# A change to a kernel

A Trainium2 kernel in raw Bass for eight cores. Each change is traced through the code before it is run; then its result is given, and at the end why.

## The inputs

From the reference program:

~~~python
kernel_name = 'mk_seq_preln_d1_jaxref_4096_3ba95e'
def setup_inputs(seed: int = 0):
    np.random.seed(seed)
    _w = jnp.asarray
    def _L0_attn_setup():
        import jax, jax.numpy as jnp
        import numpy as np
        B, S, H = (1, 2048, 4096)
        NH = 32
        Q_LORA, KV_LORA = (1536, 512)
        QK_NOPE, QK_ROPE = (128, 64)
        Q_HEAD = QK_NOPE + QK_ROPE
        V_HEAD = 128
        key = jax.random.key(seed)
        ks = jax.random.split(key, 12)
        def lin(k, out_d, in_d):
            s = 1.0 / np.sqrt(in_d)
            return jax.random.uniform(k, (out_d, in_d), jnp.float32, -s, s)
        return {'hidden_size': jax.random.normal(ks[0], (B, S, H), jnp.float32), 'Wq_c': lin(ks[1], Q_LORA, H), 'bq_c': jnp.zeros((Q_LORA,), jnp.float32), 'Wq_up': lin(ks[2], NH * Q_HEAD, Q_LORA), 'bq_up': jnp.zeros((NH * Q_HEAD,), jnp.float32), 'Wkv_c': lin(ks[3], KV_LORA + QK_ROPE, H), 'bkv_c': jnp.zeros((KV_LORA + QK_ROPE,), jnp.float32), 'Wkv_up': lin(ks[4], NH * (QK_NOPE + V_HEAD), KV_LORA), 'bkv_up': jnp.zeros((NH * (QK_NOPE + V_HEAD),), jnp.float32), 'Wo': lin(ks[5], H, V_HEAD), 'bo': jnp.zeros((H,), jnp.float32)}
    _L0_attn_in = _L0_attn_setup()
    def _L0_ffn_setup():
        import jax, jax.numpy as jnp
        import numpy as np
        B_, S, D_IN, D_OUT = (4, 2048, 4096, 4096)
        N, RANK, ALPHA = (8, 16, 32)
        SCALE = ALPHA / RANK
        key = jax.random.key(seed)
        kx, ka, kb, kw, kbias = jax.random.split(key, 5)
        x = jax.random.normal(kx, (B_, S, D_IN), dtype=jnp.float32)
        lora_A = jax.random.normal(ka, (N, RANK, D_IN), dtype=jnp.float32) * (1.0 / np.sqrt(D_IN))
        lora_B = jax.random.normal(kb, (N, D_OUT, RANK), dtype=jnp.float32) * (1.0 / np.sqrt(RANK))
        W = jax.random.normal(kw, (D_OUT, D_IN), dtype=jnp.float32) * (1.0 / np.sqrt(D_IN))
        bias = jax.random.normal(kbias, (D_OUT,), dtype=jnp.float32) * 0.01
        lora_weights = jnp.full((N,), 1.0 / N, dtype=jnp.float32)
        return {'x': x, 'lora_A': lora_A, 'lora_B': lora_B, 'W': W, 'bias': bias, 'lora_weights': lora_weights}
    _L0_ffn_in = _L0_ffn_setup()
    _d = {
        "L0_attn_hidden_size": _L0_attn_in["hidden_size"],
        "L0_attn_Wq_c": _L0_attn_in["Wq_c"],
        "L0_attn_bq_c": _L0_attn_in["bq_c"],
        "L0_attn_Wq_up": _L0_attn_in["Wq_up"],
        "L0_attn_bq_up": _L0_attn_in["bq_up"],
        "L0_attn_Wkv_c": _L0_attn_in["Wkv_c"],
        "L0_attn_bkv_c": _L0_attn_in["bkv_c"],
        "L0_attn_Wkv_up": _L0_attn_in["Wkv_up"],
        "L0_attn_bkv_up": _L0_attn_in["bkv_up"],
        "L0_attn_Wo": _L0_attn_in["Wo"],
        "L0_attn_bo": _L0_attn_in["bo"],
        "L0_ffn_lora_A": _L0_ffn_in["lora_A"],
        "L0_ffn_lora_B": _L0_ffn_in["lora_B"],
        "L0_ffn_W": _L0_ffn_in["W"],
        "L0_ffn_bias": _L0_ffn_in["bias"],
        "L0_ffn_lora_weights": _L0_ffn_in["lora_weights"],
    }
    _x0 = _d["L0_attn_hidden_size"]
    _d["L0_attn_hidden_size"] = jax.random.normal(jax.random.fold_in(jax.random.key(seed), 1), (1, 8192, 4096), dtype=_x0.dtype)
    del _x0
    return _d
~~~

## The kernel

This version passes the check below. Parts that the changes do not touch are left out, as marked.

~~~python
import math
import numpy as np
import concourse.bass as bass
import concourse.mybir as mybir
from concourse.bass_utils import run_bass_kernel_spmd
from contextlib import ExitStack
F32 = mybir.dt.float32
BF16 = mybir.dt.bfloat16
AF = mybir.ActivationFunctionType
ALU = mybir.AluOpType
AX = mybir.AxisListType
NCORE = 8
S = 8192
D = 4096
TOK = 1024
NPAIR = 16
NH = 32
NST = 32
QL = 1536
QH = 192
NOPE = 128
VH = 128
ISQ = 1.0 / math.sqrt(QH)
EPS = 1e-5
NTB = 16
FORDER = (4, 0, 1, 2, 3)
ST_SUM1 = 2
ST_SUM0 = 18
ST_NEGC = 24
ST_Q = (3, 5, 7, 11, 13, 15)
def build_nc():
    nc = bass.Bass("TRN2", target_bir_lowering=False)
    d_xT = nc.dram_tensor("xT_til", [NTB, 128, 32 * 512], F32, kind="ExternalInput")
    d_wqc = nc.dram_tensor("wqc_til", [4, 128, 32 * 384], F32, kind="ExternalInput")
    d_bqc = nc.dram_tensor("bqc_t", [128, 12], F32, kind="ExternalInput")
    d_wqup = nc.dram_tensor("wqup_til", [128, NPAIR, 12 * 384], F32, kind="ExternalInput")
    d_bqup = nc.dram_tensor("bqup_t", [128, 48], F32, kind="ExternalInput")
    d_wkvc = nc.dram_tensor("wkvc_til", [128, 32 * 576], F32, kind="ExternalInput")
    d_bkvc = nc.dram_tensor("bkvc_t", [128, 5], F32, kind="ExternalInput")
    d_wkK = nc.dram_tensor("wkK_til", [128, NH, 4 * 128], F32, kind="ExternalInput")
    d_bkK = nc.dram_tensor("bkupK_t", [128, 32], F32, kind="ExternalInput")
    d_wkV = nc.dram_tensor("wkV_til", [128, NH, 4 * 128], F32, kind="ExternalInput")
    d_bkV = nc.dram_tensor("bkvV_cols", [128, 32], F32, kind="ExternalInput")
    d_woT = nc.dram_tensor("woT", [VH, D], F32, kind="ExternalInput")
    d_bo = nc.dram_tensor("bo_t", [128, 32], F32, kind="ExternalInput")
    d_wfT = nc.dram_tensor("wffn_til", [32, 128, 32 * 128], F32, kind="ExternalInput")
    d_fb = nc.dram_tensor("ffnb_t", [128, 32], F32, kind="ExternalInput")
    d_laT = nc.dram_tensor("loraA_til", [128, 32 * 128], F32, kind="ExternalInput")
    d_lbT = nc.dram_tensor("loraBT", [128, D], F32, kind="ExternalInput")
    d_lw = nc.dram_tensor("lwrep", [128, 1], F32, kind="ExternalInput")
    d_ones = nc.dram_tensor("ones_row", [1, 128], F32, kind="ExternalInput")
    d_qcF = nc.dram_tensor("qcF_dram", [2, 128, 12 * 512], BF16)
    d_out = nc.dram_tensor("outT_c", [D, TOK], F32, kind="ExternalOutput")
    with ExitStack() as ctx:
        E = ctx.enter_context
        def sb(name, shape, dt=F32):
            return E(nc.sbuf_tensor(name, shape, dt))
        def sem(name):
            return E(nc.semaphore(name))
# ... lines 60 to 67 left out
        sb_bvsum = sb("sb_bvsum", [128, 1])
        sb_invd = sb("sb_invd", [128, 128])
        sb_neg1 = sb("sb_neg1", [128, 1], BF16)
        sb_nws = sb("sb_nws", [128, 5])
        sb_nwq = sb("sb_nwq", [128, 12])
        sb_invd_bf = sb("sb_invd_bf", [128, 128], BF16)
        sb_bo = sb("sb_bo", [128, 32])
# ... lines 75 to 86 left out
        AR_N = 51456
        OS_BASE = AR_N - 1536
        arena = sb("arena", [128, AR_N])
        class Carver:
            def __init__(self, base=0, limit=AR_N):
                self.off = base
                self.limit = limit
            def take(self, nfree, dtype):
                ef32 = nfree if dtype == F32 else (nfree + 1) // 2
                ef32 = (ef32 + 15) & ~15
                assert self.off + ef32 <= self.limit
                ap = arena[:, self.off:self.off + ef32]
                self.off += ef32
                if dtype == BF16:
                    ap = ap.bitcast(BF16)[:, 0:nfree]
                return ap
        ps = E(nc.psum_tensor("ps", [128, 4096], F32))
        def bank(b):
            return ps[:, b * 512:(b + 1) * 512]
        B = Carver()
        b_kvn = [B.take(S, BF16) for _ in range(4)]
        b_rope = B.take(S // 2, BF16)
        AB = B.off
        A = Carver(AB)
        a_w = A.take(32 * 578, BF16).rearrange("p (c f) -> p c f", c=32)
        a_x0 = A.off
        a_x = [A.take(8 * 512, BF16).rearrange("p (c f) -> p c f", c=8) for _ in range(8)]
        a_sq = [A.take(1024, F32) for _ in range(2)]
        a_acc = A.take(1024, F32)
        a_m = [A.take(512, F32) for _ in range(2)]
        a_rs = [A.take(512, F32) for _ in range(2)]
# ... lines 118 to 120 left out
        def a_wq(buf, dc):
            o = 2048 + 3072 * buf + (dc % 8) * 384
            return b_kvn[dc // 8][:, o:o + 384]
        B = Carver(a_x0, a_x0 + 4 * 2048)
# ... lines 125 to 130 left out
        B = Carver(AB, a_x0)
# ... lines 132 to 134 left out
        B = Carver(a_x0 + 4 * 2048, OS_BASE)
# ... lines 136 to 144 left out
        C = Carver(0, 16384)
# ... lines 146 to 148 left out
        C = Carver(AB, AB + 4096)
        c_wf = [C.take(32 * 128, BF16).rearrange("p (c f) -> p c f", c=32) for _ in range(2)]
        C = Carver(a_x0, a_x0 + 3072 + 2304)
        c_xE = [C.take(TOK, F32) for _ in range(3)]
        c_woT = C.take(D, BF16)
        C = Carver(a_x0 + 8192, a_x0 + 8192 + 4096)
        c_xV = [C.take(TOK, F32) for _ in range(4)]
        C = Carver(a_x0 + 8192, a_x0 + 8192 + 4096)
        c_wf += [C.take(32 * 128, BF16).rearrange("p (c f) -> p c f", c=32) for _ in range(2)]
        C = Carver(16384, AB)
        c_lb = C.take(D, BF16)
        C = Carver(AB + 4096, a_x0)
        c_x2b = [C.take(TOK, BF16) for _ in range(8)]
        C = Carver(a_x0 + 3072 + 2304, a_x0 + 8192)
        c_m = C.take(TOK, F32)
        c_rs = C.take(TOK, F32)
        C = Carver(a_x0 + 8192 + 4096, OS_BASE)
# ... lines 166 to 173 left out
        def c_xT(i):
            return c_xV[i] if i < 4 else c_xE[i - 4] if i < 7 else c_ring[(i - 7) % 6]
        s_const = sem("s_const")
        s_xc = [sem(f"s_xc{i}") for i in range(8)]
# ... lines 178 to 194 left out
        nws_mm = sem("nws_mm")
        nws_ev = sem("nws_ev")
        sq_rdy = sem("sq_rdy")
        sq_add = sem("sq_add")
        row_cp = sem("row_cp")
        sb_mm = sem("sb_mm")
        eq_mm = sem("eq_mm")
        m_cp = sem("m_cp")
        nm2 = sem("nm2")
        var_r = sem("var_r")
        std_r = sem("std_r")
        rs_r = sem("rs_r")
        x_rd = sem("x_rd")
        ev1 = sem("ev1")
        ev2 = sem("ev2")
# ... lines 210 to 263 left out
        ff_b = sem("ff_b")
        fr_ev = sem("fr_ev")
        fo = sem("fo")
        def ev_kv(tb, k):
            return (tb * 5 if tb < 2 else 24 + tb * 5) + k + 1
        def ev_q(j):
            return 10 + j + 1
        def xc(tb, c):
            n = tb * 4 + c
            return n % 8, 16 * (n // 8 + 1)
        def wait_phase_a(e):
            e.wait_ge(ev_fin, ev_kv(NTB - 1, 4))
            e.wait_ge(kv_mm, 5 * NTB)
            e.wait_ge(rope_lo, NTB)
            for i in range(2):
                e.wait_ge(s_rdup[i], 16 * NTB // 2)
            for i in range(2):
                e.wait_ge(s_qcst[i], 16 * 12)
        def wait_phase_b(e):
            e.wait_ge(os_bf, 1)
            e.wait_ge(pv_mm, NH * NST)
            e.wait_ge(p_exp, NH * NST * 2)
            e.wait_ge(up_ev, NH * 32)
        def wait_block_14(e):
            e.wait_ge(kv_mm, 5 * 15)
            e.wait_ge(sq_add, 16 * 15)
        def qev(p, g):
            return 8 * p + 4 * (g // 3) + (1, 2, 4)[g % 3]
        def up_bank(u):
            return bank(u % 4) if u < 32 else bank(6)
# ... lines 294 to 303 left out
        def wait_bank8(e, use):
            i = order8.index(use)
            if i == 0:
                return
            last = order8[i - 1]
            if last[0] == "q":
                e.wait_ge(q_ev, qev(last[1], last[2]))
            elif last[0] == "negc":
                e.wait_ge(negc, last[1] + 1)
            else:
                e.wait_ge(rcp, last[1] + 1)
# ... lines 315 to 319 left out
            def dup_rope(tb):
                y.wait_ge(ev_fin, ev_kv(tb, 0))
                y.dma_start(out=b_rope[64:128, tb * 256:tb * 256 + 256], in_=a_rst[tb % 2][0:64, :]).then_inc(s_rdup[tb % 2], 16)
# ... lines 323 to 331 left out
            def load_qch(p, half):
                y.dma_start(out=b_qch, in_=bass.AP(d_qcF, half * (128 * 12 * 512),
                                                   [[12 * 512, 128], [512, 12], [1, 512]])).then_inc(s_qch[half], 16)
            def dup_q_rope(p, half):
                y.wait_ge(q_ev, qev(p, 3 * half + 2))
                cols = slice(half * 512, half * 512 + 512)
                q0, q1 = b_Qr[2 * p % 3], b_Qr[(2 * p + 1) % 3]
                y.dma_start(out=q0[64:128, cols], in_=q0[0:64, cols]).then_inc(s_qdup, 16)
                y.dma_start(out=q1[0:64, cols], in_=q1[64:128, cols]).then_inc(s_qdup, 16)
# ... lines 341 to 353 left out
            def load_xT(i):
                slot = i if i < 7 else 7 + (i - 7) % 6
                y.dma_start(out=c_xT(i).rearrange("p (a b) -> p a b", a=2),
                            in_=bass.AP(d_xT, (i % 32) * 512, [[32 * 512, 128], [128 * 32 * 512, 2], [1, 512]])
                            ).then_inc(s_xT[slot], 16)
# ... lines 359 to 371 left out
        def gpsimd_prog(g):
            g.memset(a_w[:, :, 576:577], 1.0).then_inc(w1_set, 1)
            def load_x(n):
                g.dma_start(out=a_x[n % 8].rearrange("p c f -> p (c f)"),
                            in_=bass.AP(d_xT, (n // 4) * (128 * 32 * 512) + (n % 4) * 4096, [[32 * 512, 128], [1, 4096]])
                            ).then_inc(s_xc[n % 8], 16)
            def load_wq(pas):
                for l in range(4):
                    o = 2048 + 3072 * (pas % 2)
                    g.dma_start(out=b_kvn[l][:, o:o + 3072],
                                in_=bass.AP(d_wqc, pas * (128 * 32 * 384) + l * 3072, [[32 * 384, 128], [1, 3072]])
                                ).then_inc(s_wqc[pas % 2], 16)
# ... lines 384 to 403 left out
            def load_wk(h):
                g.dma_start(out=b_wkK[h % 2], in_=bass.AP(d_wkK, h * 512, [[NH * 512, 128], [128, 4], [1, 128]])).then_inc(s_wkK[h % 2], 16)
                g.dma_start(out=b_wkV[h % 2], in_=bass.AP(d_wkV, h * 512, [[NH * 512, 128], [128, 4], [1, 128]])).then_inc(s_wkV[h % 2], 16)
            def load_wqup(p):
                g.dma_start(out=b_wqup, in_=bass.AP(d_wqup, p * (12 * 384), [[NPAIR * 12 * 384, 128], [384, 12], [1, 384]])).then_inc(s_wqup, 16)
# ... lines 409 to 412 left out
            for h in range(NH):
# ... lines 414 to 419 left out
                if h % 2 == 0:
                    g.wait_ge(q_max, h // 2 + 1)
                    g.tensor_reduce(sb_qm[:, :], sb_qmax[:, :], AX.C, ALU.max).then_inc(g_q, 1)
                g.wait_ge(k_max, h + 1)
                g.tensor_reduce(sb_km[:, :], sb_kmax[:, :], AX.C, ALU.max).then_inc(g_k, 1)
                if h % 2 == 0 and h // 2 + 1 < NPAIR:
                    g.wait_ge(q_mm, 6 * (h // 2 + 1))
                    load_wqup(h // 2 + 1)
            def load_wf(o):
                g.dma_start(out=c_wf[o % 4].rearrange("p c f -> p (c f)"),
                            in_=bass.AP(d_wfT, o * (128 * 32 * 128), [[32 * 128, 128], [1, 32 * 128]])).then_inc(s_wf[o % 4], 16)
# ... lines 431 to 443 left out
                g.wait_ge(nw_mm, o - 2)
                load_wf(o)
        def scalar_prog(s):
            def squares(tb, c):
                slot, val = xc(tb, c)
                s.wait_ge(s_xc[slot], val)
                for d in range(4):
                    i = c * 4 + d
                    if i >= 2:
                        s.wait_ge(sq_add, tb * 16 + max(i - 2, 1))
                    elif tb > 0:
                        s.wait_ge(sq_add, (tb - 1) * 16 + 14 + i)
                    s.activation(a_sq[i % 2], a_x[slot][:, 2 * d:2 * d + 2, :].rearrange("p c f -> p (c f)"),
                                 AF.Square).then_inc(sq_rdy, 1)
            def copy_row(tb):
                s.wait_ge(kv_mm, tb * 5 + 1)
                if tb >= 2:
                    s.wait_ge(ev1, ev_kv(tb - 2, 4) if tb >= 4 else ev_q(23))
                s.copy(a_m[tb % 2][64:65, :], bank(4)[64:65, :]).then_inc(row_cp, 1)
            def copy_mean(tb):
                s.wait_ge(sb_mm, tb + 1)
                s.copy(a_m[tb % 2], bank(5)).then_inc(m_cp, 1)
            def root_rs(tb):
                s.wait_ge(var_r, tb + 1)
                s.activation(a_rs[tb % 2], a_rs[tb % 2], AF.Sqrt).then_inc(std_r, 1)
            def finish_kv(tb, k):
                f = FORDER[k]
                n = ev_kv(tb, k)
                s.wait_ge(ev2, n)
                cols = slice(tb * 512, tb * 512 + 512)
                if f == 4:
                    t = a_t[(n - 1) % 2][0:64, :].rearrange("p (j e k) -> p j e k", e=2, k=128)
                    s.activation(b_rope[0:64, tb * 256:tb * 256 + 256].rearrange("p (j k) -> p j k", k=128), t[:, :, 0, :],
                                 AF.Identity, bias=sb_bkvc[0:64, 4:5]).then_inc(rope_lo, 1)
                    if tb >= 2:
                        s.wait_ge(s_rdup[tb % 2], 16 * (tb // 2))
                    s.activation(a_rst[tb % 2][0:64, :].rearrange("p (j k) -> p j k", k=128), t[:, :, 1, :],
                                 AF.Identity, bias=sb_bkvc[0:64, 4:5]).then_inc(ev_fin, 1)
                else:
                    s.activation(b_kvn[f][:, cols], a_t[(n - 1) % 2], AF.Identity,
                                 bias=sb_bkvc[:, f:f + 1]).then_inc(ev_fin, 1)
            def finish_q(j):
                n = ev_q(j)
                fg = (j // 6) * 3 + j % 3
                s.wait_ge(ev2, n)
                if j >= 2:
                    s.wait_ge(s_qcst[j % 2], 16 * (j // 2))
                s.activation(a_qcst[j % 2], a_t[(n - 1) % 2], AF.Identity, bias=sb_bqc[:, fg:fg + 1]).then_inc(ev_fin, 1)
            s.wait_ge(s_const, 16 * 9)
            for c in range(4):
                squares(0, c)
            for tb in range(NTB):
                ahead = tb != 1 and tb < NTB - 1
                copy_row(tb)
                if ahead:
                    squares(tb + 1, 0)
                copy_mean(tb)
                root_rs(tb)
                if ahead:
                    squares(tb + 1, 1)
                finish_kv(tb, 0)
                finish_kv(tb, 1)
                if ahead:
                    squares(tb + 1, 2)
                finish_kv(tb, 2)
                finish_kv(tb, 3)
                if ahead:
                    squares(tb + 1, 3)
                finish_kv(tb, 4)
                if tb == 1:
                    for j in range(24):
                        finish_q(j)
                    for c in range(4):
                        squares(2, c)
            wait_phase_a(s)
            def evict_up(u):
                h, i = u // 32, u % 32
                s.wait_ge(up_mm, u + 1)
                if i < 16:
                    if i == 0 and h >= 2:
                        s.wait_ge(sc_mm, 2 * NST * (h - 1))
                    s.activation(b_K[h % 2][:, i * 512:i * 512 + 512], up_bank(u), AF.Identity,
                                 bias=sb_bkK[:, h:h + 1]).then_inc(up_ev, 1)
                else:
                    if i == 16 and h >= 2:
                        s.wait_ge(pv_mm, NST * (h - 1))
                    s.copy(b_V[h % 2][:, (i - 16) * 512:(i - 16) * 512 + 512], up_bank(u)).then_inc(up_ev, 1)
            for u in range(32):
                evict_up(u)
# ... lines 533 to 546 left out
            for dc in range(32):
                s.wait_ge(x2_ev, dc + 1)
                if dc >= 2:
                    s.wait_ge(sq2_add, max(dc - 2, 1))
                s.activation(c_sq[dc % 2], c_x2b[dc], AF.Square).then_inc(sq2_rdy, 1)
            s.wait_ge(mean_mm, 1)
            s.copy(c_m, ps[:, 0:1024]).then_inc(m2_cp, 1)
            s.wait_ge(var2, 1)
            s.activation(c_rs, c_rs, AF.Sqrt).then_inc(std2, 1)
# ... lines 556 to 559 left out
        def vector_prog(v):
            v.wait_ge(s_const, 16 * 9)
            v.tensor_scalar(sb_coef[:, :], sb_lw[:, :], scalar1=2.0, scalar2=None, op0=ALU.mult).then_inc(v_coef, 1)
            v.reduce_sum(sb_bvsum[:, :], sb_bkV[:, :], AX.X).then_inc(v_bvsum, 1)
            v.memset(sb_invd[:, :], 1.0 / D).then_inc(a_set, 1)
            v.memset(sb_neg1[:, :], -1.0).then_inc(a_set, 1)
            v.memset(sb_onef[:, :], 1.0).then_inc(a_set, 1)
            v.memset(sb_invd_bf[:, :], 1.0 / D).then_inc(a_set, 1)
            v.tensor_tensor(sb_bres[:, :], sb_bo[:, :], sb_fb[:, :], ALU.add).then_inc(bres, 1)
            def add_squares(tb, c):
                for i in range(c * 4, c * 4 + 4):
                    if i == 0:
                        continue
                    v.wait_ge(sq_rdy, tb * 16 + i + 1)
                    if i == 1:
                        if tb > 0:
                            v.wait_ge(eq_mm, tb)
                        v.tensor_tensor(a_acc, a_sq[0], a_sq[1], ALU.add).then_inc(sq_add, 1)
                    else:
                        v.wait_ge(sq_add, tb * 16 + i - 1)
                        v.tensor_tensor(a_acc, a_acc, a_sq[i % 2], ALU.add).then_inc(sq_add, 1)
                if c == 3:
                    v.wait_ge(sq_add, tb * 16 + 15)
                    v.tensor_tensor(a_acc[:, 0:512], a_acc[:, 0:512], a_acc[:, 512:1024], ALU.add).then_inc(sq_add, 1)
            def scales(tb):
                m, rs = a_m[tb % 2], a_rs[tb % 2]
                v.wait_ge(m_cp, tb + 1)
                if tb >= 2:
                    v.wait_ge(ev2, ev_kv(tb - 2, 4) if tb >= 4 else ev_q(23))
                v.scalar_tensor_tensor(rs, m, -1.0, m, op0=ALU.mult, op1=ALU.mult).then_inc(nm2, 1)
                v.wait_ge(nm2, tb + 1)
                v.wait_ge(eq_mm, tb + 1)
                v.scalar_tensor_tensor(rs, bank(6), EPS, rs, op0=ALU.add, op1=ALU.add).then_inc(var_r, 1)
                v.wait_ge(std_r, tb + 1)
                v.reciprocal(rs, rs).then_inc(rs_r, 1)
            def evict(n, rows, bk, nws, tb):
                t = a_t[(n - 1) % 2][0:rows, :]
                if n > 2:
                    v.wait_ge(ev_fin, n - 2)
                v.wait_ge(rs_r, tb + 1)
                v.scalar_tensor_tensor(t, a_m[tb % 2][0:rows, :], nws, bk, op0=ALU.mult, op1=ALU.add).then_inc(ev1, 1)
                v.wait_ge(ev1, n)
                v.tensor_tensor(t, t, a_rs[tb % 2][0:rows, :], ALU.mult).then_inc(ev2, 1)
            def evict_kv(tb, k):
                f = FORDER[k]
                rows = 128 if f < 4 else 64
                v.wait_ge(kv_mm, tb * 5 + k + 1)
                v.wait_ge(nws_ev, 2)
                evict(ev_kv(tb, k), rows, bank(f)[0:rows, :], sb_nws[0:rows, f:f + 1], tb)
            for c in range(4):
                add_squares(0, c)
            v.wait_ge(nws_mm, 1)
            v.tensor_copy(sb_nws[:, 0:4], bank(7)[:, 0:4]).then_inc(nws_ev, 1)
            v.tensor_copy(sb_nws[0:64, 4:5], bank(7)[0:64, 4:5]).then_inc(nws_ev, 1)
            for tb in range(NTB):
                ahead = tb != 1 and tb < NTB - 1
                if ahead:
                    add_squares(tb + 1, 0)
                scales(tb)
                if ahead:
                    add_squares(tb + 1, 1)
                evict_kv(tb, 0)
                evict_kv(tb, 1)
                if ahead:
                    add_squares(tb + 1, 2)
                evict_kv(tb, 2)
                evict_kv(tb, 3)
                if ahead:
                    add_squares(tb + 1, 3)
                evict_kv(tb, 4)
                if tb == 1:
                    for j in range(24):
                        fg, qtb = (j // 6) * 3 + j % 3, (j % 6) // 3
                        if qtb == 0:
                            v.wait_ge(nws_mm, 2 + fg)
                            v.tensor_copy(sb_nwq[:, fg:fg + 1], bank(7)[:, 8 + fg:9 + fg]).then_inc(nws_ev, 1)
                        v.wait_ge(qc_mm, j + 1)
                        v.wait_ge(nws_ev, 3 + fg)
                        evict(ev_q(j), 128, bank(j % 4), sb_nwq[:, fg:fg + 1], qtb)
                    for c in range(4):
                        add_squares(2, c)
            wait_phase_a(v)
            v.memset(b_osum, 0.0).then_inc(os_zero, 1)
            def evict_q(p, g):
                half, qch = g // 3, g % 3
                cols = slice(half * 512, half * 512 + 512)
                v.wait_ge(q_mm, 6 * p + g + 1)
                if p > 0:
                    v.wait_ge(q_max, p)
                if qch < 2:
                    h = 2 * p + qch
                    if h >= 3:
                        v.wait_ge(sc_mm, 2 * NST * (h - 2))
                    parts = [(b_Qn[h % 3], slice(0, 128))]
                else:
                    parts = [(b_Qr[2 * p % 3], slice(0, 64)), (b_Qr[(2 * p + 1) % 3], slice(64, 128))]
                    if p > 0:
                        v.wait_ge(sc_mm, 2 * NST * (2 * p - 1))
                n = qev(p, g) - len(parts)
                for i, (q, r) in enumerate(parts):
                    v.tensor_scalar(q[r, cols], bank(7)[r, :], scalar1=sb_bqup[r, 3 * p + qch:3 * p + qch + 1], scalar2=ISQ,
                                    op0=ALU.add, op1=ALU.mult).then_inc(q_ev, 1)
                for i, (q, r) in enumerate(parts):
                    v.wait_ge(q_ev, n + i + 1)
                    v.tensor_reduce(sb_qmx[r, g:g + 1], q[r, cols], AX.X, ALU.max, apply_absolute_value=True).then_inc(q_gmax, 1)
            def pair_max(p):
                v.wait_ge(q_gmax, 8 * p + 8)
                if p > 0:
                    v.wait_ge(g_q, p)
                v.tensor_reduce(sb_qmax[:, :], sb_qmx[:, :], AX.X, ALU.max).then_inc(q_max, 1)
            def k_tile_max(h, i):
                v.wait_ge(up_ev, 32 * h + i + 1)
                if h > 0:
                    v.wait_ge(k_max, h)
                v.tensor_reduce(sb_kmx[:, i:i + 1], b_K[h % 2][:, i * 512:i * 512 + 512], AX.X, ALU.max,
                                apply_absolute_value=True).then_inc(k_tmax, 1)
            def head_max(h):
                v.wait_ge(k_tmax, 16 * h + 16)
                v.wait_ge(rope_mx, 1)
                if h > 0:
                    v.wait_ge(g_k, h)
                v.tensor_reduce(sb_kmax[:, :], sb_kmx[:, :], AX.X, ALU.max).then_inc(k_max, 1)
            def bound(h):
                v.wait_ge(g_q, h // 2 + 1)
                v.wait_ge(g_k, h + 1)
                if h > 0:
                    v.wait_ge(nc_mm, h)
                v.tensor_tensor(sb_cqk[:, :], sb_qm[:, :], sb_km[:, :], ALU.mult).then_inc(cqk1, 1)
                v.wait_ge(cqk1, h + 1)
                v.tensor_scalar(sb_cqk[:, :], sb_cqk[:, :], scalar1=-float(QH), scalar2=-45.0,
                                op0=ALU.mult, op1=ALU.max).then_inc(cqk2, 1)
            def shift(h):
                v.wait_ge(nc_mm, h + 1)
                if h >= 2:
                    v.wait_ge(p_exp, 2 * NST * (h - 1))
                v.tensor_copy(sb_negc_col[:, h % 2:h % 2 + 1], bank(7)[:, 0:1]).then_inc(negc, 1)
            def epilogue(e):
                v.wait_ge(sum_mm, e + 1)
                v.reciprocal(b_fold, bank(7)).then_inc(rcp, 1)
                v.wait_ge(rcp, e + 1)
                v.wait_ge(pv_mm, 16 * (e + 1))
                v.tensor_tensor(b_fold, bank(4 + e % 2), b_fold, ALU.mult).then_inc(o_mul, 1)
                v.wait_ge(o_mul, e + 1)
                v.wait_ge(os_zero, 1)
                o = b_osum[:, (e % 2) * 512:(e % 2) * 512 + 512]
                if e > 1:
                    v.wait_ge(o_add, e - 1)
                v.tensor_tensor(o, o, b_fold, ALU.add).then_inc(o_add, 1)
# ... lines 708 to 764 left out
            def add_squares2(dc):
                v.wait_ge(sq2_rdy, dc + 1)
                if dc == 1:
                    v.tensor_tensor(c_acc, c_sq[0], c_sq[1], ALU.add).then_inc(sq2_add, 1)
                else:
                    v.wait_ge(sq2_add, dc - 1)
                    v.tensor_tensor(c_acc, c_acc, c_sq[dc % 2], ALU.add).then_inc(sq2_add, 1)
# ... lines 772 to 784 left out
            def copy_sums(n):
                v.wait_ge(nw_mm, n + 1)
                v.tensor_copy(sb_nwf[:, n:n + 1], bank(7)[:, n:n + 1]).then_inc(nw_ev, 1)
# ... lines 788 to 791 left out
            v.wait_ge(nw_ev, 1)
            v.scalar_tensor_tensor(c_acc, c_m, sb_nwf[:, 0:1], ps[:, 1024:2048], op0=ALU.mult, op1=ALU.add).then_inc(ht_a, 1)
            v.wait_ge(ht_a, 1)
            v.wait_ge(v_coef, 1)
            v.tensor_scalar(c_hT, c_acc, scalar1=sb_coef[:, :], scalar2=None, op0=ALU.mult).then_inc(ht_ev, 1)
            for o in range(32):
                copy_sums(o + 1)
                for j in range(2):
# ... lines 800 to 806 left out
                    v.scalar_tensor_tensor(c_t2[j], bank(6), sb_bres[:, o:o + 1], c_xT(32 + o)[:, half],
                                           op0=ALU.add, op1=ALU.add).then_inc(fr_ev, 1)
                    v.wait_ge(ff_mm, n + 1)
                    v.wait_ge(nw_ev, o + 2)
                    v.scalar_tensor_tensor(c_t1[j], c_m[:, half], sb_nwf[:, o + 1:o + 2], bank((2 * o + 4) % 6 + j),
                                           op0=ALU.mult, op1=ALU.add).then_inc(ff_a, 1)
                    v.wait_ge(ff_a, n + 1)
                    v.wait_ge(rs2, 1)
                    v.tensor_tensor(c_t1[j], c_t1[j], c_rs[:, half], ALU.mult).then_inc(ff_b, 1)
                    v.wait_ge(ff_b, n + 1)
                    v.wait_ge(fr_ev, n + 1)
                    if n >= 4:
                        v.wait_ge(s_out[n % 4], 16 * (n // 4))
                    v.tensor_tensor(c_outs[n % 4], c_t1[j], c_t2[j], ALU.add).then_inc(fo, 1)
        def tensor_prog(t):
            def kv_chunk(tb, k, c):
                f = FORDER[k]
                rows = 128 if f < 4 else 65
                slot, val = xc(tb, c)
                if c == 0 and tb > 0:
                    t.wait_ge(ev1, ev_q(20 + f) if tb == 2 and f < 4 else ev_kv(tb - 1, k))
                if k == 0:
                    t.wait_ge(s_xc[slot], val)
                    if tb == 0:
                        t.wait_ge(s_wkvc[c], 16)
                for d in range(8):
                    dc = c * 8 + d
                    mm = t.matmul(bank(f)[0:rows, :], a_w[:, dc, f * 128:f * 128 + rows], a_x[slot][:, d, :],
                                  start=(dc == 0), stop=(dc == 31))
                if c == 3:
                    mm.then_inc(kv_mm, 1)
                elif k == 4 and tb >= 2:
                    mm.then_inc(x_rd, 1)
            def kv_block(tb, k):
                for c in range(4):
                    kv_chunk(tb, k, c)
            def statistics(tb):
                t.wait_ge(row_cp, tb + 1)
                if tb > 0:
                    t.wait_ge(m_cp, tb)
                t.matmul(bank(5), sb_invd[64:65, :], a_m[tb % 2][64:65, :], start=True, stop=True).then_inc(sb_mm, 1)
                t.wait_ge(sq_add, (tb + 1) * 16)
                if tb > 0:
                    t.wait_ge(var_r, tb)
                t.matmul(bank(6), sb_invd[:, :], a_acc[:, 0:512], start=True, stop=True).then_inc(eq_mm, 1)
            def weight_sums(col, rows, chunks):
                for dc in range(32):
                    mm = t.matmul(bank(7)[0:rows, col:col + 1], chunks(dc), sb_neg1[:, :], start=(dc == 0), stop=(dc == 31))
                return mm
            t.wait_ge(s_const, 16 * 9)
            t.wait_ge(a_set, 4)
# ... lines 858 to 860 left out
                    kv_chunk(0, k, c)
            for f in range(5):
                rows = 128 if f < 4 else 64
                mm = weight_sums(f, rows, lambda dc: a_w[:, dc, f * 128:f * 128 + rows])
            mm.then_inc(nws_mm, 1)
            statistics(0)
            for tb in range(1, NTB):
# ... lines 868 to 872 left out
                if tb == 1:
                    for j in range(24):
                        pas, qtb, fi = j // 6, (j % 6) // 3, j % 3
                        fg = pas * 3 + fi
                        if j % 6 == 0:
                            t.wait_ge(s_wqc[pas % 2], 64 * (pas // 2 + 1))
                        if qtb == 0:
                            t.wait_ge(nws_ev, 2 + fg)
                            weight_sums(8 + fg, 128, lambda dc: a_wq(pas % 2, dc)[:, fi * 128:fi * 128 + 128]).then_inc(nws_mm, 1)
                        t.wait_ge(ev1, ev_kv(1, j + 1) if j < 4 else ev_q(j - 4))
                        for dc in range(32):
                            mm = t.matmul(bank(j % 4), a_wq(pas % 2, dc)[:, fi * 128:fi * 128 + 128],
                                          a_x[qtb * 4 + dc // 8][:, dc % 8, :], start=(dc == 0), stop=(dc == 31))
                            if pas == 3 and fi == 2 and dc in (7, 15, 23):
                                mm.then_inc(x_rd, 1)
                        mm.then_inc(qc_mm, 1)
            def q_group(p, g):
                half, qch = g // 3, g % 3
                if qch == 0:
                    t.wait_ge(s_qch[half], 16 * (p + 1))
                t.wait_ge(s_wqup, 16 * (p + 1))
                wait_bank8(t, ("q", p, g))
                for ql in range(12):
                    mm = t.matmul(bank(7), b_wqup[:, ql, qch * 128:qch * 128 + 128], b_qch[:, ql, :],
                                  start=(ql == 0), stop=(ql == 11))
                mm.then_inc(q_mm, 1)
            def up_tile(u):
                h, i = u // 32, u % 32
# ... lines 901 to 920 left out
            def shift_mm(h):
                t.wait_ge(cqk2, h + 1)
                wait_bank8(t, ("negc", h))
                t.matmul(bank(7)[:, 0:1], sb_ones[:, :], sb_cqk[:, :], start=True, stop=True).then_inc(nc_mm, 1)
            def sums_mm(e):
                t.wait_ge(fold, e + 1)
                wait_bank8(t, ("sum", e))
                t.matmul(bank(7), sb_onef[:, :], b_fold, start=True, stop=True).then_inc(sum_mm, 1)
            def scores(n):
                h, st = n // NST, n % NST
# ... lines 931 to 946 left out
            def values(n):
                h, st = n // NST, n % NST
                e, i = n // 16, st % 16
                if i == 0 and e >= 2:
                    t.wait_ge(o_mul, e - 1)
                t.wait_ge(p_exp, 2 * n + 2)
                for j in range(4):
                    mm = t.matmul(bank(4 + e % 2), b_V[h % 2][:, (4 * i + j) * 128:(4 * i + j) * 128 + 128],
                                  b_P[n % 3][:, j * 512:j * 512 + 512], start=(i == 0 and j == 0), stop=(i == 15 and j == 3))
                mm.then_inc(pv_mm, 1)
            for g in range(3):
                q_group(0, g)
            wait_phase_a(t)
            for u in range(16):
# ... lines 961 to 985 left out
            def attention_out(dc):
                if dc > 0:
                    t.wait_ge(x2_ev, dc)
                for j in range(2):
                    mm = t.matmul(bank(6 + j), c_woT[:, dc * 128:dc * 128 + 128], b_osbf[:, j * 512:j * 512 + 512],
                                  start=True, stop=True)
                mm.then_inc(op_mm, 1)
            def use_x2(dc):
                t.wait_ge(x2_ev, dc + 1)
                for b, w, done in ((0, sb_invd_bf[:, :], mean_mm), (2, c_la[:, dc, :], la_mm), (4, c_wf[0][:, dc, :], None)):
                    for j in range(2):
                        mm = t.matmul(bank(b + j), w, c_x2b[dc][:, j * 512:j * 512 + 512], start=(dc == 0),
                                      stop=(dc == 31 and b < 4))
                    if dc == 31 and b < 4:
                        mm.then_inc(done, 1)
# ... lines 1001 to 1012 left out
            def row_sums(n):
                if n == 0:
                    t.wait_ge(var2, 1)
                else:
                    t.wait_ge(nw_ev, n)
                for dc in range(32):
                    w = c_la[:, dc, :] if n == 0 else c_wf[(n - 1) % 4][:, dc, :]
                    mm = t.matmul(bank(7)[:, n:n + 1], w, sb_neg1[:, :], start=(dc == 0), stop=(dc == 31))
                mm.then_inc(nw_mm, 1)
            def residual(o, j):
                n = 2 * o + j
                if n > 0:
                    t.wait_ge(fr_ev, n)
                else:
                    t.wait_ge(var2, 1)
                t.matmul(bank(6), c_woT[:, o * 128:o * 128 + 128], b_osbf[:, j * 512:j * 512 + 512],
                         start=True, stop=True).then_inc(fr_mm, 1)
# ... lines 1030 to 1047 left out
            def lora(o):
                b = (2 * o + 4) % 6
                for j in range(2):
                    t.matmul(bank(b + j), c_lb[:, o * 128:o * 128 + 128], c_hT[:, j * 512:j * 512 + 512],
                             start=False, stop=True).then_inc(ff_mm, 1)
# ... lines 1053 to 1072 left out
def _stage(inputs):
    g = lambda k: np.asarray(inputs[k], np.float32)
    X = g("L0_attn_hidden_size").reshape(S, D)
# ... lines 1076 to 1090 left out
    C = np.ascontiguousarray
    PERM, KPERM, VPERM = [], [], []
# ... lines 1093 to 1129 left out
    XT = X.reshape(NTB, 512, 32, 128).transpose(0, 3, 2, 1).reshape(NTB, 128, 32 * 512)
# ... lines 1131 to 1136 left out
def kernel(**inputs):
    in_maps = _stage(inputs)
    nc = build_nc()
    res = run_bass_kernel_spmd(nc, in_maps, core_ids=list(range(NCORE)))
    out = np.concatenate([np.asarray(res.results[c]["outT_c"]).T for c in range(NCORE)], axis=0)
    return out.reshape(1, S, D).astype(np.float32)
~~~

## The check

Each version is built for the chip and then run in the instruction-level simulator with its race detector on. The run must end, and the outputs must be finite and agree with the reference within bounds. A version can fail by a data race, a semaphore race, a deadlock, NaN or inf, wrong values, a read of memory that it has not written, or a refusal by the build. The simulator fills memory that was never written with NaN and refuses most reads of bytes that still belong to an earlier tile.

## Change 1, to the kernel above

~~~diff
--- before.py
+++ after.py
@@ -68,6 +68,7 @@
         sb_bvsum = sb("sb_bvsum", [128, 1])
         sb_invd = sb("sb_invd", [128, 128])
         sb_neg1 = sb("sb_neg1", [128, 1], BF16)
+        sb_esq = sb("sb_esq", [128, 512])
         sb_nws = sb("sb_nws", [128, 5])
         sb_nwq = sb("sb_nwq", [128, 12])
         sb_invd_bf = sb("sb_invd_bf", [128, 128], BF16)
@@ -200,7 +201,7 @@
         sb_mm = sem("sb_mm")
         eq_mm = sem("eq_mm")
         m_cp = sem("m_cp")
-        nm2 = sem("nm2")
+        m2_cp1 = sem("m2_cp1")
         var_r = sem("var_r")
         std_r = sem("std_r")
         rs_r = sem("rs_r")
@@ -264,6 +265,9 @@
         ff_b = sem("ff_b")
         fr_ev = sem("fr_ev")
         fo = sem("fo")
+        def kv_bank(tb, k):
+            f = FORDER[k]
+            return bank(f if f < 4 else 4 + 3 * (tb % 2))
         def ev_kv(tb, k):
             return (tb * 5 if tb < 2 else 24 + tb * 5) + k + 1
         def ev_q(j):
@@ -444,24 +448,28 @@
                 g.wait_ge(nw_mm, o - 2)
                 load_wf(o)
         def scalar_prog(s):
-            def squares(tb, c):
-                slot, val = xc(tb, c)
-                s.wait_ge(s_xc[slot], val)
-                for d in range(4):
-                    i = c * 4 + d
+            def squares(tb, i0, i1):
+                for i in range(i0, i1):
+                    slot, val = xc(tb, i // 4)
+                    if i % 4 == 0:
+                        s.wait_ge(s_xc[slot], val)
                     if i >= 2:
                         s.wait_ge(sq_add, tb * 16 + max(i - 2, 1))
                     elif tb > 0:
                         s.wait_ge(sq_add, (tb - 1) * 16 + 14 + i)
+                    d = i % 4
                     s.activation(a_sq[i % 2], a_x[slot][:, 2 * d:2 * d + 2, :].rearrange("p c f -> p (c f)"),
                                  AF.Square).then_inc(sq_rdy, 1)
             def copy_row(tb):
                 s.wait_ge(kv_mm, tb * 5 + 1)
                 if tb >= 2:
                     s.wait_ge(ev1, ev_kv(tb - 2, 4) if tb >= 4 else ev_q(23))
-                s.copy(a_m[tb % 2][64:65, :], bank(4)[64:65, :]).then_inc(row_cp, 1)
+                s.copy(a_m[tb % 2][64:65, :], kv_bank(tb, 0)[64:65, :]).then_inc(row_cp, 1)
             def copy_mean(tb):
                 s.wait_ge(sb_mm, tb + 1)
+                if tb >= 2:
+                    s.wait_ge(ev2, ev_kv(tb - 2, 4) if tb >= 4 else ev_q(23))
+                s.activation(a_rs[tb % 2], bank(5), AF.Square).then_inc(m2_cp1, 1)
                 s.copy(a_m[tb % 2], bank(5)).then_inc(m_cp, 1)
             def root_rs(tb):
                 s.wait_ge(var_r, tb + 1)
@@ -490,31 +498,33 @@
                     s.wait_ge(s_qcst[j % 2], 16 * (j // 2))
                 s.activation(a_qcst[j % 2], a_t[(n - 1) % 2], AF.Identity, bias=sb_bqc[:, fg:fg + 1]).then_inc(ev_fin, 1)
             s.wait_ge(s_const, 16 * 9)
-            for c in range(4):
-                squares(0, c)
+            squares(0, 0, 16)
+            copy_row(0)
             for tb in range(NTB):
                 ahead = tb != 1 and tb < NTB - 1
-                copy_row(tb)
                 if ahead:
-                    squares(tb + 1, 0)
+                    squares(tb + 1, 0, 4)
                 copy_mean(tb)
                 root_rs(tb)
                 if ahead:
-                    squares(tb + 1, 1)
+                    squares(tb + 1, 4, 6)
                 finish_kv(tb, 0)
                 finish_kv(tb, 1)
                 if ahead:
-                    squares(tb + 1, 2)
+                    squares(tb + 1, 6, 10)
                 finish_kv(tb, 2)
+                if ahead:
+                    squares(tb + 1, 10, 14)
                 finish_kv(tb, 3)
                 if ahead:
-                    squares(tb + 1, 3)
+                    squares(tb + 1, 14, 16)
+                    copy_row(tb + 1)
                 finish_kv(tb, 4)
                 if tb == 1:
                     for j in range(24):
                         finish_q(j)
-                    for c in range(4):
-                        squares(2, c)
+                    squares(2, 0, 16)
+                    copy_row(2)
             wait_phase_a(s)
             def evict_up(u):
                 h, i = u // 32, u % 32
@@ -566,30 +576,26 @@
             v.memset(sb_onef[:, :], 1.0).then_inc(a_set, 1)
             v.memset(sb_invd_bf[:, :], 1.0 / D).then_inc(a_set, 1)
             v.tensor_tensor(sb_bres[:, :], sb_bo[:, :], sb_fb[:, :], ALU.add).then_inc(bres, 1)
-            def add_squares(tb, c):
-                for i in range(c * 4, c * 4 + 4):
-                    if i == 0:
-                        continue
+            def add_squares(tb, i0, i1):
+                for i in range(max(i0, 1), i1):
                     v.wait_ge(sq_rdy, tb * 16 + i + 1)
                     if i == 1:
                         if tb > 0:
-                            v.wait_ge(eq_mm, tb)
+                            v.wait_ge(sq_add, tb * 16)
                         v.tensor_tensor(a_acc, a_sq[0], a_sq[1], ALU.add).then_inc(sq_add, 1)
                     else:
                         v.wait_ge(sq_add, tb * 16 + i - 1)
                         v.tensor_tensor(a_acc, a_acc, a_sq[i % 2], ALU.add).then_inc(sq_add, 1)
-                if c == 3:
+                if i1 == 16:
                     v.wait_ge(sq_add, tb * 16 + 15)
-                    v.tensor_tensor(a_acc[:, 0:512], a_acc[:, 0:512], a_acc[:, 512:1024], ALU.add).then_inc(sq_add, 1)
+                    if tb > 0:
+                        v.wait_ge(eq_mm, tb)
+                    v.tensor_tensor(sb_esq[:, :], a_acc[:, 0:512], a_acc[:, 512:1024], ALU.add).then_inc(sq_add, 1)
             def scales(tb):
-                m, rs = a_m[tb % 2], a_rs[tb % 2]
-                v.wait_ge(m_cp, tb + 1)
-                if tb >= 2:
-                    v.wait_ge(ev2, ev_kv(tb - 2, 4) if tb >= 4 else ev_q(23))
-                v.scalar_tensor_tensor(rs, m, -1.0, m, op0=ALU.mult, op1=ALU.mult).then_inc(nm2, 1)
-                v.wait_ge(nm2, tb + 1)
+                rs = a_rs[tb % 2]
+                v.wait_ge(m2_cp1, tb + 1)
                 v.wait_ge(eq_mm, tb + 1)
-                v.scalar_tensor_tensor(rs, bank(6), EPS, rs, op0=ALU.add, op1=ALU.add).then_inc(var_r, 1)
+                v.scalar_tensor_tensor(rs, bank(6), EPS, rs, op0=ALU.add, op1=ALU.subtract).then_inc(var_r, 1)
                 v.wait_ge(std_r, tb + 1)
                 v.reciprocal(rs, rs).then_inc(rs_r, 1)
             def evict(n, rows, bk, nws, tb):
@@ -597,6 +603,7 @@
                 if n > 2:
                     v.wait_ge(ev_fin, n - 2)
                 v.wait_ge(rs_r, tb + 1)
+                v.wait_ge(m_cp, tb + 1)
                 v.scalar_tensor_tensor(t, a_m[tb % 2][0:rows, :], nws, bk, op0=ALU.mult, op1=ALU.add).then_inc(ev1, 1)
                 v.wait_ge(ev1, n)
                 v.tensor_tensor(t, t, a_rs[tb % 2][0:rows, :], ALU.mult).then_inc(ev2, 1)
@@ -605,39 +612,37 @@
                 rows = 128 if f < 4 else 64
                 v.wait_ge(kv_mm, tb * 5 + k + 1)
                 v.wait_ge(nws_ev, 2)
-                evict(ev_kv(tb, k), rows, bank(f)[0:rows, :], sb_nws[0:rows, f:f + 1], tb)
-            for c in range(4):
-                add_squares(0, c)
+                evict(ev_kv(tb, k), rows, kv_bank(tb, k)[0:rows, :], sb_nws[0:rows, f:f + 1], tb)
+            add_squares(0, 0, 16)
             v.wait_ge(nws_mm, 1)
             v.tensor_copy(sb_nws[:, 0:4], bank(7)[:, 0:4]).then_inc(nws_ev, 1)
             v.tensor_copy(sb_nws[0:64, 4:5], bank(7)[0:64, 4:5]).then_inc(nws_ev, 1)
             for tb in range(NTB):
                 ahead = tb != 1 and tb < NTB - 1
                 if ahead:
-                    add_squares(tb + 1, 0)
+                    add_squares(tb + 1, 0, 4)
                 scales(tb)
-                if ahead:
-                    add_squares(tb + 1, 1)
                 evict_kv(tb, 0)
                 evict_kv(tb, 1)
                 if ahead:
-                    add_squares(tb + 1, 2)
+                    add_squares(tb + 1, 4, 8)
                 evict_kv(tb, 2)
+                if ahead:
+                    add_squares(tb + 1, 8, 12)
                 evict_kv(tb, 3)
                 if ahead:
-                    add_squares(tb + 1, 3)
+                    add_squares(tb + 1, 12, 16)
                 evict_kv(tb, 4)
                 if tb == 1:
                     for j in range(24):
                         fg, qtb = (j // 6) * 3 + j % 3, (j % 6) // 3
                         if qtb == 0:
                             v.wait_ge(nws_mm, 2 + fg)
-                            v.tensor_copy(sb_nwq[:, fg:fg + 1], bank(7)[:, 8 + fg:9 + fg]).then_inc(nws_ev, 1)
+                            v.tensor_copy(sb_nwq[:, fg:fg + 1], bank(4)[:, 8 + fg:9 + fg]).then_inc(nws_ev, 1)
                         v.wait_ge(qc_mm, j + 1)
                         v.wait_ge(nws_ev, 3 + fg)
                         evict(ev_q(j), 128, bank(j % 4), sb_nwq[:, fg:fg + 1], qtb)
-                    for c in range(4):
-                        add_squares(2, c)
+                    add_squares(2, 0, 16)
             wait_phase_a(v)
             v.memset(b_osum, 0.0).then_inc(os_zero, 1)
             def evict_q(p, g):
@@ -823,15 +828,22 @@
                 f = FORDER[k]
                 rows = 128 if f < 4 else 65
                 slot, val = xc(tb, c)
-                if c == 0 and tb > 0:
-                    t.wait_ge(ev1, ev_q(20 + f) if tb == 2 and f < 4 else ev_kv(tb - 1, k))
+                if c == 0 and f == 4:
+                    if tb == 1:
+                        t.wait_ge(nws_ev, 2)
+                    elif tb == 2:
+                        t.wait_ge(nws_ev, 14)
+                    elif tb > 2:
+                        t.wait_ge(ev1, ev_kv(tb - 2, 0))
+                elif c == 0 and tb > 0:
+                    t.wait_ge(ev1, ev_q(20 + f) if tb == 2 else ev_kv(tb - 1, k))
                 if k == 0:
                     t.wait_ge(s_xc[slot], val)
                     if tb == 0:
                         t.wait_ge(s_wkvc[c], 16)
                 for d in range(8):
                     dc = c * 8 + d
-                    mm = t.matmul(bank(f)[0:rows, :], a_w[:, dc, f * 128:f * 128 + rows], a_x[slot][:, d, :],
+                    mm = t.matmul(kv_bank(tb, k)[0:rows, :], a_w[:, dc, f * 128:f * 128 + rows], a_x[slot][:, d, :],
                                   start=(dc == 0), stop=(dc == 31))
                 if c == 3:
                     mm.then_inc(kv_mm, 1)
@@ -844,14 +856,15 @@
                 t.wait_ge(row_cp, tb + 1)
                 if tb > 0:
                     t.wait_ge(m_cp, tb)
+                    t.wait_ge(m2_cp1, tb)
                 t.matmul(bank(5), sb_invd[64:65, :], a_m[tb % 2][64:65, :], start=True, stop=True).then_inc(sb_mm, 1)
                 t.wait_ge(sq_add, (tb + 1) * 16)
                 if tb > 0:
                     t.wait_ge(var_r, tb)
-                t.matmul(bank(6), sb_invd[:, :], a_acc[:, 0:512], start=True, stop=True).then_inc(eq_mm, 1)
-            def weight_sums(col, rows, chunks):
+                t.matmul(bank(6), sb_invd[:, :], sb_esq[:, :], start=True, stop=True).then_inc(eq_mm, 1)
+            def weight_sums(bk, col, rows, chunks):
                 for dc in range(32):
-                    mm = t.matmul(bank(7)[0:rows, col:col + 1], chunks(dc), sb_neg1[:, :], start=(dc == 0), stop=(dc == 31))
+                    mm = t.matmul(bk[0:rows, col:col + 1], chunks(dc), sb_neg1[:, :], start=(dc == 0), stop=(dc == 31))
                 return mm
             t.wait_ge(s_const, 16 * 9)
             t.wait_ge(a_set, 4)
@@ -861,7 +874,7 @@
                     kv_chunk(0, k, c)
             for f in range(5):
                 rows = 128 if f < 4 else 64
-                mm = weight_sums(f, rows, lambda dc: a_w[:, dc, f * 128:f * 128 + rows])
+                mm = weight_sums(bank(7), f, rows, lambda dc: a_w[:, dc, f * 128:f * 128 + rows])
             mm.then_inc(nws_mm, 1)
             statistics(0)
             for tb in range(1, NTB):
@@ -878,7 +891,7 @@
                             t.wait_ge(s_wqc[pas % 2], 64 * (pas // 2 + 1))
                         if qtb == 0:
                             t.wait_ge(nws_ev, 2 + fg)
-                            weight_sums(8 + fg, 128, lambda dc: a_wq(pas % 2, dc)[:, fi * 128:fi * 128 + 128]).then_inc(nws_mm, 1)
+                            weight_sums(bank(4), 8 + fg, 128, lambda dc: a_wq(pas % 2, dc)[:, fi * 128:fi * 128 + 128]).then_inc(nws_mm, 1)
                         t.wait_ge(ev1, ev_kv(1, j + 1) if j < 4 else ev_q(j - 4))
                         for dc in range(32):
                             mm = t.matmul(bank(j % 4), a_wq(pas % 2, dc)[:, fi * 128:fi * 128 + 128],
@@ -954,6 +967,7 @@
                     mm = t.matmul(bank(4 + e % 2), b_V[h % 2][:, (4 * i + j) * 128:(4 * i + j) * 128 + 128],
                                   b_P[n % 3][:, j * 512:j * 512 + 512], start=(i == 0 and j == 0), stop=(i == 15 and j == 3))
                 mm.then_inc(pv_mm, 1)
+            t.wait_ge(ev1, ev_kv(NTB - 1, 0))
             for g in range(3):
                 q_group(0, g)
             wait_phase_a(t)
~~~

### Trace

1. The hunks, in order.
- `sb_esq` [128, 512] F32 is added in SBUF. Semaphore `nm2` becomes `m2_cp1`.
- `kv_bank`: the f = 4 output goes to bank 4 for even tb and bank 7 for odd tb.
- `squares` takes index ranges. `copy_row` reads `kv_bank`. `copy_mean` also writes Square(bank 5) into `a_rs`.
- The scalar loop issues `copy_row(tb+1)` before `finish_kv(tb, 4)`.
- `add_squares` takes ranges and folds into `sb_esq`. `scales` loses the -m·m instruction. `evict` waits for `m_cp`.
- The q weight sums move from bank 7 to bank 4, columns 8 to 19.
- `kv_chunk` gets new f = 4 waits. `statistics` waits for `m2_cp1` and reads `sb_esq`.
- PE waits for `ev_kv(NTB - 1, 0)` before `q_group(0, g)`.

2. Space. `sb_esq` costs 2048 bytes per partition. The arena takes 51456·4 = 205824. The Trainium skill's SBUF page gives 224 KiB less 16 KiB of scratch, about 208 KiB, which leaves about 7,000. The printed small tensors are 4 + 512 + 2 + 20 + 48 + 256 + 128 = 970, so about 4,000 bytes remain for the left-out ones and padding. The full total cannot be formed. The columns implied by the printed uses (biases of 128 to 192 bytes, a few 128-wide rows, the maxima) come to roughly 2 KiB, so it probably fits.

3. Does bank 7 in block 1 collide with the kv weight sums? `weight_sums(bank(7), f, ...)` fills columns 0 to 4 during block 0, whose f = 4 product is in bank 4. Vector copies them with two increments of `nws_ev`. Block 1's f = 4 chunk has `t.wait_ge(nws_ev, 2)`, which covers both copies. Closed.

4. Does the first q weight sum overwrite bank 4 while block 0's rope row is still read? It waits only for `nws_ev` 2 + 0 = 2. But PE has already passed block 1's k = 1 wait, `ev1 >= ev_kv(0,1)` = 2. Vector's `evict_kv(0, 0)` made increment 1, so its bank 4 read has finished. The scalar read of row 64 is covered by `t.wait_ge(row_cp, tb + 1)` in `statistics(0)`. Lines 868 to 872 are left out, but every kv block of tb = 1 has to be there, because q evictions need ev1 = 10. Closed.

5. Successive q sums in bank 4: fg = 1 waits for `nws_ev` 3, the copy of fg = 0, so PE does not write while Vector reads. Each column is a closed group starting with `start=(dc == 0)`, and data of closed columns survives the cleared bits as the PSUM page describes. The last copy makes `nws_ev` 2 + 12 = 14, exactly what block 2's f = 4 chunk waits for. Vector reads `bank(4)[:, 8 + fg:9 + fg]`, matching the writer's column.

6. f = 4 for later blocks. tb = 3 uses bank 7 and waits for `ev_kv(1,0)` = 6; tb = 4 uses bank 4 and waits for `ev_kv(2,0)` = 35; tb = 15 waits for `ev_kv(13,0)` = 90. Each is the last Vector reader of that bank. The scalar reader `copy_row(tb-2)` precedes it through `row_cp`, `sb_mm`, `m2_cp1`, `var_r`, `rs_r` and that eviction. For the other f values, tb = 2 keeps `ev_q(20 + f)`, and the rest keep `ev_kv(tb - 1, k)`. Closed.

7. After block 15, bank 7 still holds its rope product when `q_group(0, 0)` writes bank 7, and `wait_bank8` returns at once for the first use. The added `t.wait_ge(ev1, ev_kv(NTB - 1, 0))` is 24 + 75 + 1 = 100, after the Vector read, and by the same chain after scalar's row read. Closed.

8. `a_rs` gets a new first writer, scalar. For tb = 2 and 3 it waits for ev2 at `ev_q(23)` = 34, past all q uses of both buffers. For tb = 4 it waits for `ev_kv(2,4)` = 39. Those ev2 increments are the `t * a_rs` reads. Vector reads the square after `m2_cp1 >= tb + 1`, and `(bank6 + EPS) - rs` is E[x²] + eps - mean², the same variance. `root_rs` waits for `var_r`. Blocks 0 and 1 have no earlier reader. Square from PSUM to F32 SBUF is legal on ScalarE.

9. `a_m`: `scales` no longer waits for `m_cp`, but `evict` does, before its read. The next writer of row 64 is `copy_row(tb)`, waiting for ev1 of block tb - 2, or `ev_q(23)` for 2 and 3. PE's row read precedes `copy_mean`'s overwrite by `sb_mm`. Bank 5 is rewritten only after both `m_cp` and `m2_cp1` reach tb. Closed.

10. `sb_esq`: its writer is the fold, `sq_add` number 16(tb + 1). PE waits for that value. The next fold waits for `eq_mm` at tb, so the earlier matmul has read it. `a_acc` is now read only by Vector; the next i = 1 add waits for `sq_add >= tb * 16`, the earlier fold. The new matmul is F32 on both sides and in size as before.

11. Does the regrouping of squares deadlock? For steady tb, scalar gives squares 0 to 3, means, root, then 4 and 5. Squares 4 and 5 need adds 2 and 3, which Vector does before `scales`. After `finish_kv(tb,1)`, squares 6 to 9 need adds 4 to 7, which Vector issues after `evict_kv(tb,1)`; add 7 needs square 7, and square 7 needs only add 5. Squares 10 to 13 need adds 8 to 11, and Vector runs those after `evict_kv(tb,2)`. Squares 14 and 15 need adds 12 and 13 after `evict_kv(tb,3)`. Vector's adds 12 to 15 then precede `evict_kv(tb,4)`, which wants only `finish_kv(tb,2)`. All advance. Indices 0 and 1 still wait for the preceding block's adds 14 and 15.

12. Could early `copy_row(tb+1)` hold up `finish_kv(tb,4)` for ever? It needs `kv_mm >= 5(tb+1)+1`. PE must finish block tb, whose k = 4 needs `ev_kv(tb-1,4)`, and `statistics(tb)`, which needs means and `sq_add` already issued. Then block tb + 1's k = 0 needs `ev_kv(tb-1,0)` and x chunks that the squares before `copy_row` have waited for. Vector needs `finish_kv(tb,4)` only after `evict_kv(tb,4)`. No ring.

13. The ends. `copy_row(0)` is before the loop, `copy_row(1)` comes in tb = 0, `copy_row(2)` after the q work in tb = 1, and `copy_row(15)` in tb = 14; each is called once. For tb = 1 and 15 `ahead` is false on both engines. `squares(2, 0, 16)` pairs with `add_squares(2, 0, 16)`; its fold needs `eq_mm` 2, already observed by `scales(1)`.

14. `wait_block_14` still means 240 adds and 75 products; block 14 uses x slots 0 to 3, and early `copy_row(15)` touches none of them. The load waits in gpsimd_prog and sync_prog are left out; no printed counter they could use changes its total, except `nm2`, which is gone.

15. Forecast. No fault survives the steps. The riskiest access is the reuse of bank 4 for the q weight sums, closed by block 1's wait for `ev_kv(0,1)` together with `row_cp`; the end-of-phase use of bank 7 is closed by the added wait for ev1 = 100. Residual risk is in space and left-out lines. The version is expected to pass.

Verdict before the run: it passes the check (chance of passing: 89 in 100).

### Result

The version passed the check. It also gave the right result on a Trainium2 chip.

## Why change 1 passed

A near version failed with a data race:

~~~text
PsumBankConflict: PSUM bank conflict (core 0): PE WRITE(ps) and the earlier DVE READ(ps) both use PSUM bank 7, partitions 0-31, and nothing orders them: the earlier instruction is DVE instruction #508 and engine PE is only synchronized with DVE instructions through #504.
[cut]
~~~

From that version to this one:

~~~diff
--- before.py
+++ after.py
@@ -968,4 +968,5 @@
                                   b_P[n % 3][:, j * 512:j * 512 + 512], start=(i == 0 and j == 0), stop=(i == 15 and j == 3))
                 mm.then_inc(pv_mm, 1)
+            t.wait_ge(ev1, ev_kv(NTB - 1, 0))
             for g in range(3):
                 q_group(0, g)
~~~

The change makes `kv_bank` send the f = 4 product of odd blocks to bank 7, so block 15's rope product ends phase A there. The next PE user of bank 7 is `q_group(0, 0)`. It is issued before `wait_phase_a(t)`, and its own `wait_bank8(t, ("q", p, g))` returns for the first use in the order. The added `t.wait_ge(ev1, ev_kv(NTB - 1, 0))` waits for 24 + 75 + 0 + 1 = 100, the increment carried by Vector's `scalar_tensor_tensor` that reads bank 7 in `evict_kv(15, 0)`.

The near version lacks only that line. Its message names a PE write and an earlier DVE read of bank 7, with PE synchronised only through DVE #504 while the read is #508. The message prints no source lines, but the count settles the pair: Vector issues 505 compute instructions through block 14 and two in `scales(15)`, so #508 is the `scalar_tensor_tensor` of `evict_kv(15, 0)`. #504 is that of `evict_kv(14, 4)`, whose `ev1` count PE waits for at block 15's k = 4, and PE's next write to bank 7 after block 15 is `q_group(0, 0)`. In the old kernel f = 4 stayed in bank 4, so bank 7's last phase A readers were the `sb_nwq` copies.

The message states the fault: nothing orders these two accesses to one bank by different engines. The PSUM page states that such an overlap raises `PSUM_COLLISION` on the chip. Scalar's row read is ordered earlier through `row_cp` and `statistics`.

The trace in hindsight. The forecast was right. Step 7 decided it, with the value 100 and the first-use return of `wait_bank8`. Step 2 is partly a guess: "The full total cannot be formed"; the result settles that the kernel fits. Step 4 leans on left-out block 1 lines. Step 6 says "Each is the last Vector reader of that bank"; for tb = 3 the true fact is that `ev_kv(1,0)` = 6 is followed by no other bank 7 reader, as the q copies moved to bank 4, and for tb = 4 the last bank 4 reader is 35, so it stands. Step 14 rests on left-out load waits; the pass settles them for this run.

To carry over. When a change alternates an accumulator between PSUM banks, find which bank the last block leaves occupied, and check that the next phase's first matmul there waits for its last reader, particularly where a helper skips the wait on first use.
